# A change to a kernel

A Trainium2 kernel in raw Bass. Each change is traced through the code before it is run; then its result is given, and at the end why.

## The inputs

The reference program's inputs, by name, type and shape:

~~~text
L0_attn_x: float32 [1, 4096, 512]
L0_attn_w_qkv: float32 [1536, 512]
L0_attn_w_out: float32 [512, 512]
L0_attn_w_c1: float32 [128, 512]
L0_attn_w_c2: float32 [1, 128]
L0_ffn_w_gate: int8 [512, 2048]
L0_ffn_w_up: int8 [512, 2048]
L0_ffn_w_down: int8 [2048, 512]
L0_ffn_s_gate: float32 [2048]
L0_ffn_s_up: float32 [2048]
L0_ffn_s_down: float32 [512]
~~~

## The kernel

This version passes the check below. Parts that the changes do not touch are left out, as marked.

~~~python
from contextlib import ExitStack
import concourse.bass as bass
from concourse import mybir
F32 = mybir.dt.float32
F16 = mybir.dt.float16
BF16 = mybir.dt.bfloat16
I32 = mybir.dt.int32
ALU = mybir.AluOpType
ACT = mybir.ActivationFunctionType
AX = mybir.AxisListType
P = 128
EMB = 512
# ... lines 13 to 20 left out
KC = EMB // P
TILE = 512
NB = TILE // P
# ... lines 24 to 31 left out
def done(kind, instruction, steps=1):
    instruction.then_inc(kind[0], steps)
def wait(kind, eng, tile, n):
    sem, per_tile = kind
    value = tile * per_tile + (n + 1)
    if isinstance(value, int) and value <= 0:
        return
    eng.wait_ge(sem, value)
def free_view(ap, dims, offset=0):
    return bass.AP(ap.tensor, ap.offset + offset, [list(ap.ap[0])] + [list(d) for d in dims])
def build(nc, x, xT, w_qkvT, w_outT, w_gate, w_up, w_down, s_gate, s_up, s_down, rope, mask_mid, mask_first, unit,
# ... lines 43 to 45 left out
    S = x.shape[0]
    NT = S // TILE
    ctx = ExitStack()
    with ctx:
        def sb(name, shape, dt):
            return ctx.enter_context(nc.sbuf_tensor(name, shape, dt))
        def sem(name):
            return ctx.enter_context(nc.semaphore(name))
# ... lines 54 to 61 left out
        unit_rows = sb("unit_rows", [P, P], BF16)
        sdown = sb("sdown", [P, EMB], F32)
        tanh_scale = sb("tanh_scale", [P, STEPS], F32)
        fuse_scale = sb("fuse_scale", [P, STEPS], F32)
        largest = sb("largest", [P, 5], F32)
# ... lines 67 to 72 stand in the diff
        last_power = sb("last_power", [P, 1], F32)
        carry_scale = sb("carry_scale", [P, 1], F32)
# ... lines 75 to 78 left out
        xT_sb = sb("xT_sb", [P, NB, KC, P], F32)
# ... lines 80 to 89 left out
        x1 = sb("x1", [P, NB, EMB], F32)
# ... lines 91 to 130 left out
        bank = [ctx.enter_context(nc.psum_tensor(f"bank{i}", [P, 512], F32)) for i in range(8)]
        bank32 = [b[:, :] for b in bank]
        S_BANKS, O_BANK = (4, 6, 5), 7
# ... lines 134 to 139 left out
        DOWN_BANKS = (5, 7)
        FIRST_PARTS = (2, 2, 1, 1)
        LAST_HALVES = (slice(0, EMB // 2), slice(EMB // 2, EMB))
        LAST_BANKS = (6, 7)
        def ev(name, per_tile):
            return sem(name), per_tile
# ... lines 146 to 157 left out
        last_half_done = sem("last_half_done")
        last_half_read = sem("last_half_read")
# ... lines 160 to 177 left out
        w_summed = sem("w_summed")
# ... lines 179 to 183 left out
        first_qk_low = sem("first_qk_low")
# ... lines 185 to 194 left out
        down_read = ev("down_read", NB)
        ln2_chain = ev("ln2_chain", 4 * NB)
        y_ready = ev("y_ready", NB)
        proj_read = ev("proj_read", NB)
# ... lines 199 to 201 left out
        x1_moved = ev("x1_moved", NB)
        rstd2 = ev("rstd2", NB)
# ... lines 204 to 209 stand in the diff
        first_probsT_in = [sem(f"first_probsT_in{i}") for i in range(FIRST_TURNED)]
        first_qkT_in = [[sem(f"first_qkT_in{j}_{g}") for g in range(FIRST_PARTS[j])] for j in range(NB)]
        v_cross_in = [ev(f"v_cross_in{j}", 32) for j in range(NB)]
        x1T_in = [ev(f"x1T_in{i}", 32) for i in range(2)]
        xT_in = [ev(f"xT_in{j}", 16) for j in range(NB)]
        passed = sem("passed")
# ... lines 216 to 222 stand in the diff
        wq_even_in = [sem(f"wq_even_in{k}") for k in range(KC)]
        wq_odd_in, wv_in = sem("wq_odd_in"), sem("wv_in")
        setup = sem("setup")
        SETUP_MAXIMA = KC + 1 + NB + 2
        pool_setup = sem("pool_setup")
        v_setup = sem("v_setup")
        v_spread = sem("v_spread")
        V_SETUP_STEPS = 9
        next_xT_in = sem("next_xT_in")
        consts_ready = sem("consts_ready")
        sdown_scaled = sem("sdown_scaled")
        fuse_inverted = sem("fuse_inverted")
        raw_const = y[:, :, :].rearrange("p a n -> p (a n)")
        s_raw = ffn_tmp[:, 0, 0:2 * STEPS]
        def wait_qkT(eng, a, j):
            if isinstance(a, int) and a == 0:
                for half in range(FIRST_PARTS[j]):
                    eng.wait_ge(first_qkT_in[j][half], 32)
            else:
                wait(qkT_in[j], eng, a - 1, 31)
        def wait_qk_low(eng, a, j):
            if isinstance(a, int) and a == 0 and j < 2:
                eng.wait_ge(first_qk_low, j + 1)
            else:
                wait(qk_low, eng, a, j)
        def wait_x1T(eng, f, half):
            wait(x1T_in[half], eng, f, 31)
        def wait_xT(eng, a, j):
            wait(xT_in[j], eng, a, 15)
# ... lines 252 to 265 left out
        def x_quarters(i):
            low, high = slice(0, KC // 2), slice(KC // 2, KC)
            front, back = xT_sb[:, 2 * i, :, :], xT_sb[:, 2 * i + 1, :, :]
# ... lines 269 to 273 left out
        HALF_EMB = EMB // 2
        SWAPPED = 4 * P
        def o_quarters(i):
            front, back = (o_rows[:, 2 * i + b, :].rearrange("p (k t) -> p k t", k=KC) for b in range(2))
# ... lines 278 to 293 left out
        def o_kept_products(i):
            flat = (ffn_tmp[:, :, :].rearrange("p a n -> p (a n)"), probs[:, :, :, :].rearrange("p a h c -> p (a h c)"))
            first, third, fourth, second = [flat[part == 3 if i == 0 else part != 3][:, at * HALF_EMB:(at + 1) * HALF_EMB]
                                            for part, at in enumerate(((0, 1, 2, 0), (1, 2, 3, 3))[i])]
            return first, second, third, fourth
        def o_kept_rows(i):
            first, second, third, fourth = o_kept_products(i)
# ... lines 301 to 309 left out
        def wait_o_sum(eng, a, i, place):
            wait(o_summed, eng, a - 1, 8 * i + place[i])
# ... lines 312 to 322 left out
        def wait_probsT(eng, a, s, ffn):
            if ffn:
                wait(probsT_in[s % 4], eng, a - 1, 16 * (s // 4 + 1) - 1)
            else:
                eng.wait_ge(first_probsT_in[s % FIRST_TURNED], 16 * (s // FIRST_TURNED + 1))
        def wait_v_cross(eng, a, j):
            wait(v_cross_in[j], eng, a, 31)
# ... lines 330 to 335 left out
        def low_operands(j, i, ffn):
# ... lines 337 to 339 left out
            exact = free_view(rope_place(j, ffn)[2 * odd], [[HALF, HEADS], [0, 2], [1, HALF]], z * EMB // 2)
            high = free_view(qk_split[j % 2][:, z, 0, 0, part], [[P, HEADS], [0, 2], [1, HALF]])
            return qk_split[j % 2][:, z, :, twice, part], exact, high
        def probs_place(s, ffn):
# ... lines 344 to 349 stand in the diff
                body(t, True, True, True)
            body(NT - 1, True, True, False)
            body(NT, False, True, False)
        block = ctx.enter_context(nc.Block())
        @block.sync
        def _(sp):
            def load_xT(a, j, ffn=True):
                wait(*((pv_done, sp, a - 1, STEPS - 1) if ffn else (v_done, sp, a - 1, j)))
                src = xT.rearrange("(k p) s -> p k s", p=P)[:, :, bass.ds(a * TILE + j * P, P)]
                sp.dma_start(xT_sb[:, j, :, :], src).then_inc(xT_in[j][0], 16)
# ... lines 360 to 363 left out
            def turn_qk(a, j, sides=range(2)):
                if j == 2 and not (isinstance(a, int) and a == 0):
                    for half in range(2):
                        wait_x1T(sp, a - 1, half)
                        sp.sem_inc(passed, 1)
                if j < 2:
                    wait(x1_moved, sp, a - 1, 2 * j + 1)
                    sp.sem_inc(passed, 1)
                wait(qk_low, sp, a, j)
                sp.sem_inc(passed, 1)
# ... lines 374 to 376 left out
            def first_turn_qk(j):
                wait_qk_low(sp, 0, j)
                sp.sem_inc(passed, 1)
# ... lines 380 to 385 left out
            def first_turn_one(j, z):
# ... lines 387 to 390 left out
                sp.sem_inc(passed, 1)
                sp.dma_start_transpose(turned_block(z, j), split_flat[j % 2][:, z * HEADS * P:(z + 1) * HEADS * P])\
                    .then_inc(first_qkT_in[j][0], 16)
            def cross_v(a, j):
                wait(v_low, sp, a, j)
                for src, dst, b in ((slice(0, WINDOW), slice(WINDOW, P), j), (slice(WINDOW, P), slice(0, WINDOW), j + 1)):
                    sp.dma_start(v_cross[dst, b, :, :, :].rearrange("p h z d -> p (h z d)"),
                                 v_own[src, j, :, :, :].rearrange("p h z d -> p (h z d)")).then_inc(v_cross_in[j][0], 16)
            def load_rows(a, j):
                if j == 0:
                    wait(scores_done, sp, a, 2 * NG - 1)
                sp.dma_start(x_rows[:, j, :], x[bass.ds(a * TILE + j * P, P), :]).then_inc(rows_in, 16)
            def turn_probs(a, s, ffn):
# ... lines 404 to 410 stand in the diff
                sp.dma_start_transpose(probsT_place(s, ffn).rearrange("p z h c -> p (z h) c"),
                                       split_place(s, ffn).rearrange("p z h c -> p (z h c)"))\
                    .then_inc(probsT_in[s % 4][0] if ffn else first_probsT_in[s % FIRST_TURNED], 16)
            def turn_x1(f, j):
                wait(x1_low, sp, f, j)
                sp.sem_inc(passed, 1)
# ... lines 417 to 424 left out
            for src, dst in ((s_gate, s_raw[:, 0:STEPS]), (s_up, s_raw[:, STEPS:2 * STEPS])):
                sp.dma_start(dst, src).then_inc(const_in, 16)
# ... lines 427 to 432 left out
            sp.dma_start(sdown[:, :], s_down.to_broadcast([P, EMB])).then_inc(sdown_in, 16)
            sp.dma_start(wout[:, :, :], w_outT.rearrange("(k p) n -> p k n", p=P)).then_inc(wout_in, 16)
            sp.dma_start(x1[:, :, :], x[0:TILE, :].rearrange("(b p) n -> p b n", p=P)).then_inc(first_rows_in, 16)
            def first():
                a = 0
                for j in range(2):
                    first_turn_qk(j)
                for s in range(STEPS):
                    turn_probs(a, s, False)
                    if s == 4:
                        first_turn_one(3, 1)
                    if s in (0, 4, 6, 8):
                        cross_v(a, {0: 0, 4: 1, 6: 2, 8: 3}[s])
                    if s == 0:
                        load_xT(a + 1, 0, False)
                        first_turn_one(2, 0)
                        first_turn_one(2, 1)
                    if s == 3:
                        first_turn_one(3, 0)
                        load_xT(a + 1, 1, False)
                    if s == 9:
                        for j in range(2, NB):
                            load_xT(a + 1, j, False)
                    if s == 10:
                        load_tables(a + 1)
            def body(t, attn, ffn, more, first_x1=False):
                a, f = t, t - 1
                if attn:
                    turn_qk(a, 0)
                    if first_x1:
                        for j in range(NB):
                            turn_x1(f, j)
                    for j in range(1, NB - 1):
                        turn_qk(a, j)
                    for j in range(2):
                        cross_v(a, j)
                    for s in range(STEPS):
                        turn_probs(a, s, ffn)
                        if s < 2:
                            cross_v(a, NB - 2 + s)
                        if s in (3, 5):
                            turn_qk(a, NB - 1, (s // 2 - 1,))
                        if s in (6, 8, 10, 12):
                            load_rows(a, s // 2 - 3)
                    if more:
                        for j in range(NB):
                            load_xT(a + 1, j)
                        load_tables(a + 1)
                    wait(proj_done, sp, a, NB - 1)
                    sp.sem_inc(passed, 1)
                    for j in range(NB):
                        turn_x1(a, j)
            first()
            body(1, True, True, True, True)
            with sp.Fori(2, NT - 1) as t:
# ... lines 488 to 495 stand in the diff
            pool.wait_ge(setup, SETUP_MAXIMA)
            pool.partition_all_reduce(power[:, 0:2], largest[:, 0:2], P, bass.bass_isa.ReduceOp.absmax)\
                .then_inc(pool_setup, 1)
            pool.wait_ge(v_setup, 3)
            pool.partition_all_reduce(power[:, 2:5], largest[:, 2:5], P, bass.bass_isa.ReduceOp.absmax)\
# ... lines 501 to 506 left out
            def split_fuse(f, s):
# ... lines 508 to 523 stand in the diff
                sums = x_sums(1)
                front_low, front_high, back_low, back_high = x_quarters(1)
# ... lines 526 to 528 left out
                pool.tensor_tensor(sums[:, 0, :, :], back_low, back_high, ALU.add).then_inc(x_summed[0], 1)
# ... lines 530 to 577 left out
            def reload_columns(a):
                wait(proj_done, pool, a, NB - 1)
                pool.sem_inc(passed, 1)
# ... lines 581 to 600 left out
            def first():
                a, ffn = 0, False
                rope_sums(a, 2, ffn)
                for s in range(STEPS):
                    split_probs(a, s, ffn)
                    if s == 0:
                        split_low(a, 2, ffn)
                    if s == 2:
                        rope_sums(a, 3, ffn)
                    if s in (3, 4):
                        split_low(a, 3, ffn, range(2 * (s - 3), 2 * (s - 2)))
                    if s in (9, 10, 12):
                        sum_w({9: 0, 10: 1, 12: 2}[s])
                invert_deviation1(a, 0)
                sum_second_x()
                invert_deviation1(a, 1)
                for i in range(FIRST_TURNED):
                    pool.wait_ge(first_probsT_in[i], 16 * STEPS // FIRST_TURNED)
                wait(pv_done, pool, a, STEPS - 5)
                for src, dst in ((w_gate, wg), (w_up, wu)):
                    pool.dma_start(dst[:, :, :], src.rearrange("(k p) n -> p k n", p=P)).then_inc(wffn_in, 16)
                sum_w(3)
                split_low(a + 1, 0, True, range(2))
                invert_deviation1(a, 2)
                split_low(a + 1, 0, True, range(2, 4))
                for j in range(2):
                    keep_x1(a, j, ffn)
                invert_deviation1(a, 3)
                for j in range(2, NB):
                    keep_x1(a, j, ffn)
            def body(t, attn, ffn, more, loads=False):
                a, f = t, t - 1
                if attn:
                    for j in range(1, NB):
                        split_low(a, j, ffn)
                for s in range(STEPS):
                    if attn and s:
                        split_probs(a, s - 1, ffn)
                    if s:
                        split_fuse(f, s - 1)
                    if attn and 5 <= s < 9:
                        add_out_weights(a, f, s - 5)
                    if attn and 11 <= s < 15:
                        add_front_o(a, f, s - 11)
                    if loads and s in (6, 8, 10, 12):
                        if s == 6:
                            wait(qk_low, pool, 0, NB - 1)
                            pool.sem_inc(passed, 1)
                            wait(pv_done, pool, 0, STEPS - 1)
                        part = slice((s // 2 - 3) * STEPS // 4, (s // 2 - 2) * STEPS // 4)
                        pool.dma_start(wd[:, part, :], w_down.rearrange("(s p) n -> p s n", p=P)[:, part, :])\
                            .then_inc(wd_in, 16)
                if attn:
                    split_probs(a, STEPS - 1, ffn)
                split_fuse(f, STEPS - 1)
                if attn:
                    for j in range(NB):
# ... lines 658 to 671 stand in the diff
            body(1, True, True, True, True)
            with pool.Fori(2, NT - 1) as t:
                body(t, True, True, True)
            body(NT - 1, True, True, False)
            body(NT, False, True, False)
        @block.tensor
        def _(pe):
            def product(dst, pairs):
# ... lines 680 to 682 left out
            def qkv(j, part, dst, parts=range(KC)):
                cols = slice(part * EMB, (part + 1) * EMB)
# ... lines 685 to 687 left out
            def project_even(a, j, ffn, early=False, parts=range(KC)):
# ... lines 689 to 691 left out
                elif early:
                    wait(*((v_low, pe, a - 1, 2) if j == 0 else (proj_read, pe, a - 1, 0)))
                elif ffn:
                    wait(*((proj_read, pe, a - 1, 2 * j + 1) if j < 2 else (rope_read, pe, a, j - 2)))
# ... lines 696 to 702 left out
            def project_odd(a, j, ffn, early=False, parts=range(KC)):
                if parts[0] == 0 and early:
                    wait(*((v_low, pe, a - 1, 2) if j == 0 else (proj_read, pe, a - 1, 1)))
# ... lines 706 to 710 left out
            def project_pair(a, i, first=False):
# ... lines 712 to 719 left out
                if i == 0:
                    wait(proj_read, pe, a - 1, NB - 1)
                elif first:
                    wait(probs_ready, pe, a - 1, STEPS - 1)
                else:
                    wait(down_read, pe, a - 2, NB - 1)
                done(first_product, quarter(front_even, front_low, low_even))
                if first:
                    project_o(a - 1, NB - 1, False)
                    wait(proj_read, pe, a - 1, 2)
# ... lines 730 to 734 left out
                if first:
                    wait(proj_read, pe, a - 1, NB - 1)
# ... lines 737 to 757 left out
            def scores(a, s, ffn):
                b, g = s // NG, s % NG
                dst = s_bank(s, ffn)
# ... lines 761 to 791 left out
            def weigh_v(a, s, ffn):
# ... lines 793 to 801 left out
                dst = bank32[O_BANK][:, (s % 2) * 2 * P:(s % 2 + 1) * 2 * P]
# ... lines 803 to 810 left out
            def inner(w, s, dst, rows=slice(0, TILE)):
                cols = slice(s * P, (s + 1) * P)
# ... lines 813 to 820 left out
            def project_o_pair(a, i):
# ... lines 822 to 844 left out
                wait_o_sum(pe, a, i, SUM_SECOND)
                done(o_product, quarter(back_left, back_high, added_out(3)))
# ... lines 847 to 852 stand in the diff
                elif attn:
                    wait(*((probs_ready, pe, f + 1, STEPS - 1) if j == 0 else (o_kept, pe, f + 1, STEPS // 2 - 1)))
                else:
                    wait(down_read, pe, f - 1, j + 2)
# ... lines 857 to 859 left out
                ending = not attn and j == NB - 1
                for cols in LAST_HALVES if ending else (slice(0, EMB),):
                    dst = bank32[LAST_BANKS[LAST_HALVES.index(cols)] if ending else DOWN_BANKS[j % 2]]
# ... lines 863 to 877 left out
            def first():
                a, ffn = 0, False
                halves = (range(KC // 2), range(KC // 2, KC))
                warm_up()
                for j in range(2):
                    project_even(a, j, ffn)
                for j in range(2):
                    project_odd(a, j, ffn)
                project_even(a, 2, ffn)
                project_odd(a, 2, ffn)
                project_v(a, 0, ffn)
                scores(a, 0, ffn)
                scores(a, 1, ffn)
                project_even(a, 3, ffn)
                for s in range(2, STEPS):
                    scores(a, s, ffn)
                    if s >= 8:
                        weigh_v(a, s - 8, ffn)
                    if s in (2, 3):
                        project_odd(a, 3, ffn, parts=halves[s - 2])
                    if 4 <= s < 10:
                        project_v(a, s // 2 - 1, ffn, halves[s % 2])
                    if s in (10, 11):
                        project_even(a + 1, 0, True, True, halves[s - 10])
                    if s == 12:
                        project_o(a, 0, ffn)
                    if s in (13, 14):
                        project_odd(a + 1, 0, True, True, halves[s - 13])
                    if s == 15:
                        project_even(a + 1, 1, True, True, halves[0])
                for s in range(8, STEPS):
                    weigh_v(a, s, ffn)
                    if s == 8:
                        project_even(a + 1, 1, True, True, halves[1])
                    if s == 9:
                        project_o(a, 1, ffn)
                    if s == 11:
                        project_odd(a + 1, 1, True, True)
                    if s == 13:
                        project_o(a, 2, ffn)
                    if s == 14:
                        project_v(a + 1, 0, True)
                project_pair(a + 1, 1, True)
            def body(t, attn, ffn, more):
# ... lines 922 to 928 left out
                for s in range(STEPS):
                    gate_bank, up_bank = bank32[2 * (s % 2)], bank32[2 * (s % 2) + 1]
                    rows = slice(0, TILE)
                    if s == 0 and not attn:
                        wait(columns_in, pe, f - 1, 31)
                        wait(proj_read, pe, f, 1)
# ... lines 935 to 937 left out
                    if s == 0:
                        pe.wait_ge(wffn_in, 2 * 16)
                        for half in range(2):
                            wait_x1T(pe, f, half)
# ... lines 942 to 947 left out
                    elif s == 1:
                        wait(proj_read, pe, f, 3)
# ... lines 950 to 963 left out
                if attn:
                    project_o_pair(a, 0)
                    weigh_v(a, STEPS - 2, ffn)
                    weigh_v(a, STEPS - 1, ffn)
# ... lines 968 to 973 stand in the diff
                    project_v(a + 1, 0, ffn)
            bodies(pe, first, body)
        @block.scalar
        def _(act):
            def copy(dst, src, scale=1.0):
                return act.activation(dst, src, ACT.Copy, scale=scale)
# ... lines 980 to 1009 left out
                     v_cross[0:WINDOW, NB, :, :, :].rearrange("p h z d -> p (h z d)"), carry_scale[0:WINDOW, :])
# ... lines 1011 to 1017 stand in the diff
                wait(*((probs_low, act, a, STEPS - 2) if i else (fuse_low, act, a - 1, STEPS - 2)))
                done(o_first_kept, copy(o_kept_products(i)[0], o_places(i)[0]))
            def squares(dst, src, unused):
                act.activation(unused, src, ACT.Square, accum_out=dst).then_inc(v_setup, 1)
# ... lines 1022 to 1041 left out
            def first():
                a, ffn = 0, False
                act.wait_ge(wv_in, 16)
                squares(largest[:, 3:4], wqkv[:, :, 2 * EMB:], wd32[:, 0:KC * EMB].rearrange("p (k n) -> p k n", k=KC))
                act.wait_ge(next_xT_in, 16)
                squares(largest[:, 4:5], next_xT, wg[:, 0:2, :].rearrange("p k n -> p (k n)").bitcast(F32))
                split_high(a, 0, ffn)
                split_high(a, 1, ffn)
                exponentials(a, 0, ffn)
                exponentials(a, 1, ffn)
                keep_v(a, 0, ffn)
                keep_probs_high(a, 0, ffn)
                split_high(a, 2, ffn)
                for s in range(2, STEPS):
                    exponentials(a, s, ffn)
                    keep_probs_high(a, s - 1, ffn)
                    if s in (5, 7, 9):
                        keep_v(a, s // 2 - 1, ffn)
                    if s in (5, 6):
                        split_high(a, 3, ffn, range(2 * (s - 5), 2 * (s - 4)))
                keep_probs_high(a, STEPS - 1, ffn)
                split_high(a + 1, 0, True)
                for j in range(2):
                    split_x1_high(a, j, ffn)
                split_high(a + 1, 1, True)
                keep_first(a + 1, 1)
                carry_v(a + 1)
                for j in range(2, NB):
                    split_x1_high(a, j, ffn)
            def body(t, attn, ffn, more):
                a, f = t, t - 1
                if attn:
                    keep_v(a, 0, ffn)
                    split_high(a, 2, ffn)
                    keep_v(a, 1, ffn)
                    keep_v(a, 2, ffn)
                    split_high(a, 3, ffn)
                    exponentials(a, 0, ffn)
                    keep_v(a, NB - 1, ffn)
                    exponentials(a, 1, ffn)
                for s in range(STEPS):
                    if attn and s >= 2 and s % 2 == 0:
                        keep_probs_high(a, s - 1, ffn)
                    if attn and s >= 2:
                        exponentials(a, s, ffn)
                    if attn and s >= 2 and s % 2:
                        keep_probs_high(a, s - 1, ffn)
                    gate_tanh(f, s)
                    if attn and s - 1 in SPLIT_AT:
                        wait_qkT(act, a, 2 + SPLIT_AT.index(s - 1))
                    if attn and s == 0:
                        keep_probs_high(a, s, ffn)
                    if attn and s == 1:
                        wait(qk_low, act, a, NB - 1)
                    if s:
                        keep_fuse_high(f, s - 1)
                if attn:
                    keep_probs_high(a, STEPS - 1, ffn)
                keep_fuse_high(f, STEPS - 1)
                if attn:
                    for i in range(2):
                        keep_o_first(a, i)
                    for j in range(NB):
                        split_x1_high(a, j, ffn)
                for j in range(NB):
                    if more and j == 2:
# ... lines 1108 to 1121 stand in the diff
            bodies(act, first, body)
        @block.vector
        def _(dve):
# ... lines 1125 to 1151 left out
            def sum_second(a, i):
                first, second, fourth = kept_products(i)
# ... lines 1154 to 1156 left out
            def sum_fourth(a, i):
                first, second, fourth = kept_products(i)
# ... lines 1159 to 1161 left out
            def sum_back_odd(a, i):
                first, second, fourth = kept_products(i)
# ... lines 1164 to 1211 left out
            def sum_o_second(a, i):
                first, second, third, fourth = o_kept_products(i)
# ... lines 1214 to 1217 left out
            def sum_o_third(a, i):
                first, second, third, fourth = o_kept_products(i)
# ... lines 1220 to 1223 left out
            def sum_o_fourth(a, i):
                first, second, third, fourth = o_kept_products(i)
# ... lines 1226 to 1311 left out
            def moments(chain, tile, first, rows, i):
                done(chain, dve.bn_stats(stats[:, i, :], rows))
                wait(chain, dve, tile, first)
                dve.memset(wait_taker[:, :], 0.0)
                done(chain, dve.bn_aggr(mean_var[:, i, :], stats[:, i, :]))
                wait(chain, dve, tile, first + 1)
# ... lines 1318 to 1322 left out
            def start_x1(a, j, ffn):
                wait(proj_read, dve, a, j)
                moments(ln1_chain, a, 3 * j, rows_place(ffn)[:, j, :], j % 2)
            def finish_x1(a, j, ffn):
                wait(rstd1, dve, a, j)
                rows = rows_place(ffn)[:, j, :]
                done(x1_ready, dve.tensor_scalar(rows, rows, mean_var[:, j % 2, 0:1],
                                                  rstd[:, j % 2:j % 2 + 1], ALU.subtract, ALU.mult))
            def split_x1(a, j, ffn):
                wait(x1_high, dve, a, j)
# ... lines 1333 to 1362 stand in the diff
                wait(ln2_chain, dve, f, 4 * j + 1)
                dve.memset(wait_taker[:, :], 0.0)
                done(ln2_chain, dve.bn_aggr(mean_var[:, i, :], stats[:, 2:4, :].rearrange("p a n -> p (a n)")))
# ... lines 1366 to 1379 stand in the diff
                wait(probs_low, dve, a - 1, STEPS - 1)
                n = 8 * (a - 1)
                for i in range(2):
                    front_low, front_high, back_low, back_high = x_quarters(i)
                    done(x_summed, dve.tensor_tensor(x_sums(i)[:, 0, :, :], back_low, back_high, ALU.add))
# ... lines 1385 to 1395 left out
            def next_scales(a, ffn):
# ... lines 1397 to 1402 stand in the diff
                wait(scale_chain, dve, a, 1)
                done(scale_chain, dve.tensor_tensor(wider[:, :], big, last_power[:, :], ALU.max))
                wait(scale_chain, dve, a, 2)
                dve.tensor_copy(last_power[:, :], big)
                done(scale_chain, dve.tensor_tensor(new_scale[:, 0:1], wider[:, :], power[:, 1:2], ALU.mult))
                wait(scale_chain, dve, a, 3)
                dve.tensor_scalar(qk_scale[:, 2:3], new_scale[:, 0:1], new_scale[:, 0:1], SCALE, ALU.mult, ALU.mult)
# ... lines 1410 to 1437 left out
            def first_fuse_scales():
# ... lines 1439 to 1441 left out
                dve.reciprocal(fuse_inv[:, :], power[:, 2:3]).then_inc(fuse_inverted, 1)
# ... lines 1443 to 1448 left out
            def first():
# ... lines 1450 to 1510 left out
                split_x1(a, 3, ffn)
# ... lines 1512 to 1519 stand in the diff
                    for s in range(2):
# ... lines 1521 to 1532 left out
                if attn:
# ... lines 1534 to 1566 left out
                    if more:
# ... lines 1568 to 1570 left out
                        split_x1(a, j, ffn)
                start_y(f, 0)
# ... lines 1573 to 1584 stand in the diff
                    carry_keys(a + 1)
                    start_tables(a + 1)
                finish_y(f, NB - 1)
                if more:
# ... lines 1589 to 1593 left out
                    sum_back_odd(a + 1, 1)
                    rope_sums(a + 1, 1, True)
# ... lines 1596 to 1601 stand in the diff
                dve.tensor_scalar(power[:, 2:3], power[:, 2:3], 1e-12, None, ALU.max)
                dve.tensor_scalar(bits, bits, 1, EXPONENT_BITS, ALU.logical_shift_right, ALU.bitwise_and)\
                    .then_inc(v_setup, 1)
                dve.wait_ge(v_setup, 4)
                dve.tensor_scalar(roots, roots, 2.0 ** 64, 2.0 ** -40, ALU.mult, ALU.max).then_inc(v_setup, 1)
                dve.reciprocal(v_ratio[:, 0:1], power[:, 1:2]).then_inc(v_setup, 1)
            def first_v_scale():
                dve.wait_ge(v_setup, 6)
                dve.scalar_tensor_tensor(out=wider[:, :], in0=power[:, 3:4], scalar=0.125, in1=v_ratio[:, 0:1],
                                         op0=ALU.mult, op1=ALU.mult).then_inc(v_setup, 1)
                dve.wait_ge(v_setup, 7)
                dve.reciprocal(v_ratio[:, 1:2], wider[:, :])
                dve.tensor_scalar(v_ratio[:, 0:1], wider[:, :], 2.0 ** -PROB_BITS, None, ALU.mult).then_inc(v_setup, 1)
                dve.wait_ge(v_setup, 8)
                dve.tensor_tensor(v_scale[:, :], qk_scale[:, 0:2], v_ratio[:, :], ALU.mult).then_inc(v_setup, 1)
# ... lines 1617 to 1637 left out
            dve.tensor_reduce(part_max[:, KC:KC + 1], wqkv[:, :, EMB:2 * EMB], AX.XY, ALU.max,
                              apply_absolute_value=True).then_inc(setup, 1)
            for j in range(2, NB):
                x_maximum(j)
            dve.wait_ge(setup, SETUP_MAXIMA - 2)
# ... lines 1643 to 1651 stand in the diff
            dve.tensor_scalar(tanh_scale[:, :], s_raw[:, 0:STEPS], 0.5 / X1_SCALE, None, ALU.mult)
            dve.tensor_tensor(fuse_scale[:, :], s_raw[:, 0:STEPS], s_raw[:, STEPS:2 * STEPS], ALU.mult)\
                .then_inc(consts_ready, 1)
            dve.wait_ge(pool_setup, 2)
            big = power[:, 0:2]
            chained(dve.tensor_scalar(big, big, 1e-12, None, ALU.max))
            chained(dve.tensor_scalar(big.bitcast(I32), big.bitcast(I32), EXPONENT_BITS, None, ALU.bitwise_and))
            dve.tensor_copy(last_power[:, :], power[:, 0:1])
            chained(dve.tensor_scalar(power[:, 1:2], power[:, 1:2], 0.125, None, ALU.mult))
            chained(dve.tensor_tensor(qk_scale[:, 0:1], power[:, 0:1], power[:, 1:2], ALU.mult))
            dve.tensor_scalar(qk_scale[:, 2:3], qk_scale[:, 0:1], qk_scale[:, 0:1], SCALE, ALU.mult, ALU.mult)
            chained(dve.reciprocal(qk_scale[:, 1:2], qk_scale[:, 0:1]))
            dve.tensor_scalar(qk_scale[:, 3:4], qk_scale[:, 2:3], -1.0, None, ALU.mult)
# ... lines 1665 to 1671 stand in the diff
    import numpy as np
    import concourse.bacc as bacc
# ... lines 1674 to 1689 left out
    mask_mid = np.concatenate([window, window], axis=0).astype(np.float32)
    mask_first = np.concatenate([start, window], axis=0).astype(np.float32)
# ... lines 1692 to 1714 left out
~~~

## The check

Each version is built for the chip and then run in the instruction-level simulator with its race detector on. The run must end, and the outputs must be finite and agree with the reference within bounds. A version can fail by a data race, a semaphore race, a deadlock, NaN or inf, wrong values, a read of memory that it has not written, or a refusal by the build. The simulator fills memory that was never written with NaN and refuses most reads of bytes that still belong to an earlier tile. The race detector takes semaphore waits and drains, with what follows from them, as order. Queue order serves between TensorE's matmuls and transposes, except in the row-tile case below; on another engine it does not order a compute instruction's write after an earlier compute instruction's read, whatever the distance. It also counts as data races, when nothing orders them, two engines on one PSUM bank and 32-partition quadrant, reads included; two matmuls from different row tiles of one tiling mode into one bank and quadrant; and two Pool instructions in which different Q7 cores both read or both write the same 16 partitions, the cores being counted from each operand's start partition. A wait on an engine's compute instruction covers its earlier compute instructions. Most reads of SBUF or PSUM bytes last written under another tensor's name are refused, padding included.

## Change 1, to the kernel above

~~~diff
--- before.py
+++ after.py
@@ -67,6 +67,7 @@
         power = sb("power", [P, 5], F32)
         part_max = sb("part_max", [P, KC + 1], F32)
         x_max = sb("x_max", [P, NB], F32)
+        next_max = sb("next_max", [P, 1], BF16)
         qk_scale = sb("qk_scale", [P, 4], F32)
         new_scale = sb("new_scale", [P, 2], F32)
         wider = sb("wider", [P, 1], F32)
@@ -204,6 +205,7 @@
         rstd1 = ev("rstd1", NB)
         xmax_found = ev("xmax_found", 1)
         xmax_spread = ev("xmax_spread", 1)
+        xmax_read = ev("xmax_read", 1)
         scale_chain = ev("scale_chain", 8)
         qkT_in = [ev(f"qkT_in{j}", 32) for j in range(NB)]
         probsT_in = [ev(f"probsT_in{i}", 16 * STEPS // 4) for i in range(4)]
@@ -216,7 +218,7 @@
         tables_in = sem("tables_in")
         rows_in = sem("rows_in")
         first_rows_in = sem("first_rows_in")
-        y_moved = [sem(f"y_moved{i}") for i in range(2)]
+        y_moved = [sem(f"y_moved{j}") for j in range(NB)]
         wd_in = sem("wd_in")
         first_q_low = sem("first_q_low")
         wout_in, wffn_in, const_in, sdown_in = sem("wout_in"), sem("wffn_in"), sem("const_in"), sem("sdown_in")
@@ -344,6 +346,16 @@
             if ffn or s % 4 < 2:
                 return probs[:, s % 2, :, :]
             return ffn_tmp[:, s % 2, :].rearrange("p (h c) -> p h c", h=HG)
+        def halved_bodies(eng, first, front, back, body):
+            first()
+            front(1, True)
+            with eng.Fori(1, NT - 2) as t:
+                back(t, True)
+                front(t + 1, True)
+            back(NT - 2, True)
+            front(NT - 1, False)
+            back(NT - 1, False)
+            body(NT)
         def bodies(eng, first, body):
             first()
             with eng.Fori(1, NT - 1) as t:
@@ -404,7 +416,7 @@
                 wait(pv_done, sp, a, s - (4 if ffn else FIRST_TURNED))
                 sp.sem_inc(passed, 1)
                 if ffn and s in (2, 3):
-                    sp.wait_ge(y_moved[s - 2], ((a - 1) * (NB // 2) + 1) * 16)
+                    wait(ln2_chain, sp, a - 2, 4 * s)
                     sp.sem_inc(passed, 1)
                 wait(probs_low, sp, a, s)
                 sp.sem_inc(passed, 1)
@@ -488,8 +500,8 @@
                 body(t, True, True, True)
             body(NT - 1, True, True, False)
             body(NT, False, True, False)
-            for i in range(2):
-                sp.wait_ge(y_moved[i], 16 * (1 + NT * NB // 2))
+            for j in range(NB):
+                sp.wait_ge(y_moved[j], 16 * NT)
         @block.gpsimd
         def _(pool):
             pool.memset(half_power[:, :], -0.5).then_inc(pool_setup, 1)
@@ -508,16 +520,13 @@
                 wait(fuse_high, pool, f, s)
                 done(fuse_low, pool.tensor_tensor(fuse[:, s, 1, :], ffn_tmp[:, s % 2, :], fuse[:, s, 0, :],
                                                   ALU.subtract))
-            def spread_maximum(a):
-                wait(xmax_found, pool, a - 1, 0)
-                pool.sem_inc(passed, 1)
-                done(xmax_spread, pool.partition_all_reduce(power[:, 0:1], largest[:, 0:1], P,
-                                                            bass.bass_isa.ReduceOp.absmax))
             def keep_x1(a, j, ffn):
                 wait(x1_ready, pool, a, j)
                 if not ffn:
                     pool.sem_inc(x1_moved[0], 1)
                     return
+                pool.sem_inc(passed, 1)
+                pool.wait_ge(y_moved[j], a * 16)
                 pool.sem_inc(passed, 1)
                 done(x1_moved, pool.tensor_copy(x1[:, j, :], rows_place(ffn)[:, j, :]))
             def sum_second_x():
@@ -658,14 +667,13 @@
                         invert_deviation1(a, j)
                         if j == 1:
                             reload_columns(a)
-                    if more:
-                        spread_maximum(a)
                 for j in range(NB):
                     i = 2 + j % 2
                     wait(ln2_chain, pool, f, 4 * j + 3)
                     done(rstd2, pool.tensor_tensor(rstd[:, i:i + 1], mean_var[:, i, 1:2], half_power[:, :], ALU.pow))
-                    if attn:
-                        keep_x1(a, j, ffn)
+                    if attn and j >= 2:
+                        for kept in range(2 * j - 4, 2 * j - 2):
+                            keep_x1(a, kept, ffn)
                 if more:
                     split_low(a + 1, 0, ffn)
             first()
@@ -847,6 +855,11 @@
                 wait(added, pe, a - 1, 3)
                 wait_o_sum(pe, a, i, SUM_FOURTH)
                 done(proj_done, quarter(front_right, added_o(i, 3), high_right), 2)
+            def spread_maximum(a):
+                wait(xmax_found, pe, a - 1, 0)
+                wait(proj_read, pe, a, 1)
+                done(xmax_spread, pe.matmul(bank32[0][:, 0:P], free_view(next_max[:, :], [[0, P]]), unit_rows[:, :],
+                                            start=True, stop=True))
             def down(f, j, attn):
                 if j >= 2:
                     wait(down_read, pe, f, j - 2)
@@ -968,6 +981,8 @@
                     project_o_pair(a, 1)
                 for j in range(NB):
                     down(f, j, attn)
+                    if more and j == 1:
+                        spread_maximum(a)
                 if more:
                     for i in range(2):
                         project_pair(a + 1, i)
@@ -1011,7 +1026,7 @@
             def keep_first(a, i):
                 wait(first_product, act, a - 1, turn_of(i))
                 if i:
-                    act.wait_ge(y_moved[0], ((a - 1) * (NB // 2) + 1) * 16)
+                    wait(ln2_chain, act, a - 2, 4 * 2)
                 done(first_kept, copy(kept_products(i)[0], pair_banks(i)[0]))
             def keep_o_first(a, i):
                 wait(o_product, act, a - 1, 6 * i + O_FIRST)
@@ -1108,14 +1123,14 @@
                         keep_first(a + 1, 0)
                     wait(y_ready, act, f, j)
                     dst = out[bass.ds(f * TILE + j * P, P), :]
-                    act.dma_start(dst, y[:, j % 2, :]).then_inc(y_moved[j % 2], 16)
+                    act.dma_start(dst, x1[:, j, :]).then_inc(y_moved[j], 16)
                 if more:
                     keep_first(a + 1, 1)
                     split_high(a + 1, 0, ffn)
                     carry_v(a + 1)
                     split_high(a + 1, 1, ffn)
-            act.dma_start(raw_const[:, 0:P], mask_first).then_inc(y_moved[0], 16)
-            act.dma_start(raw_const[:, P:2 * P], mask_mid).then_inc(y_moved[1], 16)
+            act.dma_start(raw_const[:, 0:P], mask_first).then_inc(const_in, 16)
+            act.dma_start(raw_const[:, P:2 * P], mask_mid).then_inc(const_in, 16)
             act.dma_start(raw_const[:, 2 * P:3 * P], unit).then_inc(const_in, 16)
             act.wait_ge(consts_ready, 1)
             copy(warm[:, :], tanh_scale[:, 0:1])
@@ -1333,30 +1348,31 @@
                 done(x1_low, dve.scalar_tensor_tensor(out=x1_split[:, j, 1, :], in0=rows_place(ffn)[:, j, :], scalar=X1_SCALE,
                                                        in1=x1_split[:, j, 0, :], op0=ALU.mult, op1=ALU.subtract))
             def start_y(f, j):
-                rows_y, i = y[:, j % 2, :], 2 + j % 2
+                scaled, rows_y, i = y[:, j % 2, :], x1[:, j, :], 2 + j % 2
                 wait(down_done, dve, f, j)
-                dve.wait_ge(y_moved[j % 2], (f * (NB // 2) + (j // 2 + 1)) * 16)
-                done(down_read, dve.tensor_tensor(rows_y, bank32[DOWN_BANKS[j % 2]], sdown[:, :], ALU.mult))
+                if j >= 2:
+                    wait(ln2_chain, dve, f, 4 * (j - 2))
+                done(down_read, dve.tensor_tensor(scaled, bank32[DOWN_BANKS[j % 2]], sdown[:, :], ALU.mult))
                 if j == 0:
                     wait(x1_moved, dve, f, NB - 1)
                 wait(down_read, dve, f, j)
-                done(ln2_chain, dve.tensor_tensor(rows_y, rows_y, x1[:, j, :], ALU.add))
+                done(ln2_chain, dve.tensor_tensor(rows_y, scaled, rows_y, ALU.add))
                 wait(ln2_chain, dve, f, 4 * j)
                 moments(ln2_chain, f, 4 * j + 1, rows_y, i)
             def start_last_y(f):
                 j = NB - 1
                 i = 2 + j % 2
-                dve.wait_ge(y_moved[j % 2], (f * (NB // 2) + (j // 2 + 1)) * 16)
+                wait(ln2_chain, dve, f, 4 * (j - 2))
                 for half, cols in enumerate(LAST_HALVES):
-                    rows_y = y[:, j % 2, cols]
+                    scaled, rows_y = y[:, j % 2, cols], x1[:, j, cols]
                     if half == 0:
                         dve.wait_ge(last_half_done, 1)
                     else:
                         wait(down_done, dve, f, j)
-                    dve.tensor_tensor(rows_y, bank32[LAST_BANKS[half]][:, cols], sdown[:, cols], ALU.mult)\
+                    dve.tensor_tensor(scaled, bank32[LAST_BANKS[half]][:, cols], sdown[:, cols], ALU.mult)\
                         .then_inc(last_half_read, 1)
                     dve.wait_ge(last_half_read, 2 * half + 1)
-                    dve.tensor_tensor(rows_y, rows_y, x1[:, j, cols], ALU.add).then_inc(last_half_read, 1)
+                    dve.tensor_tensor(rows_y, scaled, rows_y, ALU.add).then_inc(last_half_read, 1)
                     dve.wait_ge(last_half_read, 2 * half + 2)
                     last = dve.bn_stats(stats[:, 2 + half, :], rows_y)
                 done(ln2_chain, last, 2)
@@ -1366,14 +1382,14 @@
                 wait(ln2_chain, dve, f, 4 * j + 2)
                 done(ln2_chain, dve.tensor_scalar(mean_var[:, i, 1:2], mean_var[:, i, 1:2], EPS, None, ALU.add))
             def finish_y(f, j):
-                rows_y, i = y[:, j % 2, :], 2 + j % 2
+                rows_y, i = x1[:, j, :], 2 + j % 2
                 wait(rstd2, dve, f, j)
                 done(y_ready, dve.tensor_scalar(rows_y, rows_y, mean_var[:, i, 0:1], rstd[:, i:i + 1],
                                                  ALU.subtract, ALU.mult))
             def tile_maximum(a):
                 for j in range(NB):
                     wait_xT(dve, a + 1, j)
-                done(xmax_found, dve.tensor_reduce(largest[:, 0:1], xT_sb[:, :, :, :].rearrange("p j k t -> p (j k t)"),
+                done(xmax_found, dve.tensor_reduce(next_max[:, :], xT_sb[:, :, :, :].rearrange("p j k t -> p (j k t)"),
                                                    AX.X, ALU.max, apply_absolute_value=True))
             def sum_x(a, f):
                 wait(fuse_low, dve, f, STEPS - 1)
@@ -1397,6 +1413,8 @@
                 big, bits = power[:, 0:1], power[:, 0:1].bitcast(I32)
                 if ffn:
                     wait(xmax_spread, dve, a - 1, 0)
+                    done(xmax_read, dve.tensor_reduce(big, bank32[0][:, 0:P], AX.X, ALU.max))
+                    wait(xmax_read, dve, a - 1, 0)
                 done(scale_chain, dve.tensor_scalar(big, big if ffn else power[:, 4:5], 1e-12, None, ALU.max))
                 wait(scale_chain, dve, a, 0)
                 done(scale_chain, dve.tensor_scalar(bits, bits, EXPONENT_BITS, None, ALU.bitwise_and))
@@ -1512,8 +1530,8 @@
                 rope_front(a + 1, 1)
                 rope_back(a + 1, 1)
                 rope_sums(a + 1, NB - 1, True)
-            def body(t, attn, ffn, more):
-                a, f = t, t - 1
+            def front(t, more, attn=True):
+                a, f, ffn = t, t - 1, True
                 if attn:
                     for j in range(2):
                         split_v(a, j, ffn)
@@ -1573,12 +1591,13 @@
                 if more:
                     sum_x(a + 1, f)
                     next_scales(a, ffn)
-                for j in range(1, NB if attn else NB - 1):
+                for j in range(1, NB - 1):
                     start_y(f, j)
                     finish_y(f, j - 1)
-                if not attn:
-                    start_last_y(f)
-                    finish_y(f, NB - 2)
+            def back(t, more):
+                a, f, ffn = t, t - 1, True
+                start_y(f, NB - 1)
+                finish_y(f, NB - 2)
                 if more:
                     sum_second(a + 1, 0)
                     sum_fourth(a + 1, 0)
@@ -1596,6 +1615,11 @@
                     rope_front(a + 1, 1)
                     rope_back(a + 1, 1)
                     rope_sums(a + 1, NB - 1, True)
+            def last_body(t):
+                front(t, False, False)
+                start_last_y(t - 1)
+                finish_y(t - 1, NB - 2)
+                finish_y(t - 1, NB - 1)
             def first_v_bounds():
                 roots, bits = power[:, 3:5], power[:, 3:5].bitcast(I32)
                 dve.wait_ge(v_spread, 1)
@@ -1643,9 +1667,7 @@
             dve.tensor_reduce(largest[:, 0:1], x_max[:, :], AX.X, ALU.max).then_inc(setup, 1)
             dve.tensor_reduce(largest[:, 1:2], part_max[:, :], AX.X, ALU.max).then_inc(setup, 1)
             count[0] += 2
-            dve.wait_ge(const_in, 3 * 16)
-            for i in range(2):
-                dve.wait_ge(y_moved[i], 16)
+            dve.wait_ge(const_in, 5 * 16)
             dve.tensor_copy(mask_start[:, :], raw_const[:, 0:P])
             dve.tensor_copy(mask_tile[:, :], raw_const[:, P:2 * P])
             dve.tensor_copy(unit_rows[:, :], raw_const[:, 2 * P:3 * P])
@@ -1665,7 +1687,7 @@
             dve.wait_ge(consts_ready, 1)
             dve.tensor_reduce(largest[:, 2:3], fuse_scale[:, :], AX.X, ALU.max,
                               apply_absolute_value=True).then_inc(v_setup, 1)
-            bodies(dve, first, body)
+            halved_bodies(dve, first, front, back, last_body)
 _OUT = (1, 4096, 512)
 def kernel(L0_attn_x, L0_attn_w_qkv, L0_attn_w_out, L0_attn_w_c1, L0_attn_w_c2, L0_ffn_w_gate, L0_ffn_w_up,
            L0_ffn_w_down, L0_ffn_s_gate, L0_ffn_s_up, L0_ffn_s_down):
~~~

### Trace

1. The diff in order.
 - New SBUF `next_max` [P,1] BF16; new event `xmax_read`.
 - `y_moved` grows from two semaphores to four, one per block j.
 - New `halved_bodies`: the DVE loop is rotated into `front`/`back`.
 - `turn_probs` and `keep_first` wait on `ln2_chain` instead of `y_moved`.
 - SP's final wait becomes four waits of 16*NT.
 - Pool loses `spread_maximum`; `keep_x1` gains a wait on `y_moved[j]`, and its calls move to j=2 and j=3.
 - PE gains `spread_maximum`: a matmul into bank 0, after `down(f,1)`.
 - ACT stores `x1[:, j, :]` instead of `y`; the mask loads now count on `const_in`.
 - `start_y`, `start_last_y` and `finish_y` use `y` as scratch and `x1` in place.
 - `tile_maximum` writes `next_max`; `next_scales` reduces bank 0 into `power[:, 0:1]`.
 - Setup waits `const_in` for 5*16.

2. Rotated loop. NT = 4096/512 = 8. `front(1)`; then t=1..5 does `back(t)`, `front(t+1)`, so fronts reach 6; then `back(6)`, `front(7, False)`, `back(7, False)`, `last_body(8)`. The old form ran t=1..6, then 7, then 8. Each front is followed by its own back. `front` starts y blocks 0, 1 and 2 and finishes 0 and 1; `back` starts 3, finishes 2 and, after the sums, 3. `last_body` runs `front(8, False, False)`, `start_last_y(7)`, then finishes 2 and 3. Nothing is lost or doubled, and `a`, `f`, `ffn` are bound in both halves.

3. Setup counts. `const_in` receives s_gate, s_up, mask_first, mask_mid and unit: 5*16 = 80, and DVE waits for 80. This is the full sum, so no partial fill from another DMA can meet it. The old waits on the masks at a=1 vanish: `wait(ln2_chain, sp, -1, 8)` gives -16+9 = -7 and returns. `raw_const` in `y` is read by DVE copies before `consts_ready`, which ACT waits for; SP's first transpose in body 1 is far behind products of that setup. No gap appears there.

4. Does `ln2_chain` really cover the scratch? Per tile it has 16 steps: 4j add, 4j+1 bn_stats, 4j+2 bn_aggr, 4j+3 add EPS. The last read of `y[:,0]` is the j=2 add, index 8; of `y[:,1]`, the j=3 add, index 12. SP for s=2 and s=3 waits indices 8 and 12 of tile a-2: at a=2 the values are 9 and 13. `keep_first(a+1,1)` gets index 8 of tile f: value 16f+9, the last read of `y[:,0]`, the same slot that the old `y_moved[0]` wait named. Both match.

5. Scratch reuse on DVE itself, since queue order does not order a write after a read there. j=2 waits index 0 and j=3 waits index 4, the adds of the same slot. For j=0 and 1 DVE already waited indices 8 and 12 of the previous tile inside `start_y`. `start_last_y` waits index 4, the j=1 add on `y[:,1]`. Covered.

6. `x1` as output buffer. At f=0 `x1` holds the first tile's rows in place. ACT's `split_x1_high` reads are covered by DVE's `wait(x1_high, dve, a, j)` in `split_x1`; DVE's own x1_low reads precede many waits. Later `start_y(f,0)` waits `x1_moved(f,3)`. The ACT store waits `y_ready`. Pool's overwrite `keep_x1(a,j)` waits `y_moved[j] >= 16a`; stores f=0..a-1 give exactly a increments. At a=1 that is 16, at a=7, 112. The end waits 128 = 8 stores. The next store on one semaphore needs `x1_moved`, which needed the previous count, so two DMAs never share it in flight.

7. Can Pool's new waits close a cycle? Pool: rstd2(0), rstd2(1), rstd2(2), keep 0, keep 1, rstd2(3), keep 2, keep 3. `y_moved[0]` needs `finish_y(f,0)`, after `start_y(f,1)`, needing rstd2(0). `y_moved[1]` needs `finish_y(f,1)`, after `start_y(f,2)`, needing rstd2(1). Both are given before keep 0. `y_moved[2]` needs `start_y(f,3)` and ACT's `keep_first(a+1,0)`, which waits for PE's pair product behind `down(f,3)`; none printed needs Pool's later work. `y_moved[3]` needs `finish_y(f,3)` after `sum_second(a+1,0)`, `sum_fourth(a+1,0)`, `carry_keys` and `start_tables`. The bodies of those four are left out, so whether one waits for `x1_moved(a,3)` or `qk_low(a+1,0)` is not visible. No printed line closes a ring.

8. PE `spread_maximum`. Stationary `free_view(next_max, [[0, P]])` makes lhsT[k,m] = max_k; with identity `unit_rows` the output row is every partition's maximum, and the DVE reduce over 128 columns gives the global one on each partition. BF16 rounding may lift the exponent by one power; only the exponent is kept and it is a scale. 512 bytes fit one bank, start=True overwrites, both operands are BF16, and the output is fp32 PSUM. The reduce takes a maximum, so no sum is kept in low precision.

9. Bank 0 conflicts. Before: `wait(proj_read, pe, a, 1)`; the existing s=0 gate product in the non-attention body uses the same event for banks 0 and 1, and s=1 uses index 3 for banks 2 and 3. After: who keeps `project_pair(a+1,0)` off bank 0 while DVE reduces? Nothing on PE waits `xmax_read`. PE runs `down(f,3)` first, with `wait(down_read, pe, f, 1)`; that increment is `start_y(f,1)`, later on DVE than `next_scales`, so it covers the reduce. `down(f,2)` itself uses bank 5. Ordered.

10. Spread cycle? `next_scales` waits `xmax_spread`, issued after `down(f,1)`; down 0 and 1 wait on probs and o_kept, already passed. `tile_maximum` precedes `next_scales`, as the old Pool path required. Counts: body a waits value a for found, spread and read; one increment each. Rewriting `next_max` follows DVE's `xmax_spread` wait; rewriting `power[:,0:1]` follows the `scale_chain` index 3 wait, which covers the `last_power` copy.

11. Weaker cover from rstd2. Formerly `rstd2(f,2)` covered keep_x1 0 and 1, and `rstd2(f,3)` covered 0 to 2; now they cover none and 0 to 1. If a left-out DVE write into the `rows_place(True)` bytes leaned on that, it would race. The printed reuses are explicit: `turn_qk` waits `x1_moved(a-1, 2j+1)`, and `load_rows` sits behind `scores_done`, itself behind those turns. The places of `kept_products` are left out.

12. Weighing. Every printed count and hazard closes. The riskiest new access is the DVE read of bank 0 against the following pair products, closed by `wait(down_read, pe, f, j - 2)` at j=3. What stays open is the later keep_x1 copies against unseen lines, as a race or a ring. The forecast is a pass.

Verdict before the run: it passes the check (chance of passing: 75 in 100).

### Result

The version passed the check. It also gave the right result on a Trainium2 chip.

## Why change 1 passed

A near version failed with a semaphore race:

~~~text
SemaphoreRace: Activation (I-5688) increments semaphore 199:y_moved0 from 32 to 48 and is not ordered after Pool (I-1008)'s wait for it >= 32, which can be met by Activation (I-5668) (incremented it to 32) and also by this update: on hardware the wait may pass after either.
~~~

From that version to this one:

~~~diff
--- before.py
+++ after.py
@@ -219,5 +219,5 @@
         rows_in = sem("rows_in")
         first_rows_in = sem("first_rows_in")
-        y_moved = [sem(f"y_moved{i}") for i in range(2)]
+        y_moved = [sem(f"y_moved{j}") for j in range(NB)]
         wd_in = sem("wd_in")
         first_q_low = sem("first_q_low")
@@ -501,6 +501,6 @@
             body(NT - 1, True, True, False)
             body(NT, False, True, False)
-            for i in range(2):
-                sp.wait_ge(y_moved[i], 16 * (1 + NT * NB // 2))
+            for j in range(NB):
+                sp.wait_ge(y_moved[j], 16 * NT)
         @block.gpsimd
         def _(pool):
@@ -527,5 +527,5 @@
                     return
                 pool.sem_inc(passed, 1)
-                pool.wait_ge(y_moved[j % 2], ((a - 1) * (NB // 2) + j // 2 + 2) * 16)
+                pool.wait_ge(y_moved[j], a * 16)
                 pool.sem_inc(passed, 1)
                 done(x1_moved, pool.tensor_copy(x1[:, j, :], rows_place(ffn)[:, j, :]))
@@ -1124,5 +1124,5 @@
                     wait(y_ready, act, f, j)
                     dst = out[bass.ds(f * TILE + j * P, P), :]
-                    act.dma_start(dst, x1[:, j, :]).then_inc(y_moved[j % 2], 16)
+                    act.dma_start(dst, x1[:, j, :]).then_inc(y_moved[j], 16)
                 if more:
                     keep_first(a + 1, 1)
@@ -1130,6 +1130,6 @@
                     carry_v(a + 1)
                     split_high(a + 1, 1, ffn)
-            act.dma_start(raw_const[:, 0:P], mask_first).then_inc(y_moved[0], 16)
-            act.dma_start(raw_const[:, P:2 * P], mask_mid).then_inc(y_moved[1], 16)
+            act.dma_start(raw_const[:, 0:P], mask_first).then_inc(const_in, 16)
+            act.dma_start(raw_const[:, P:2 * P], mask_mid).then_inc(const_in, 16)
             act.dma_start(raw_const[:, 2 * P:3 * P], unit).then_inc(const_in, 16)
             act.wait_ge(consts_ready, 1)
@@ -1668,7 +1668,5 @@
             dve.tensor_reduce(largest[:, 1:2], part_max[:, :], AX.X, ALU.max).then_inc(setup, 1)
             count[0] += 2
-            dve.wait_ge(const_in, 3 * 16)
-            for i in range(2):
-                dve.wait_ge(y_moved[i], 16)
+            dve.wait_ge(const_in, 5 * 16)
             dve.tensor_copy(mask_start[:, :], raw_const[:, 0:P])
             dve.tensor_copy(mask_tile[:, :], raw_const[:, P:2 * P])
~~~

The easiest place to break was the store semaphore. Stores now read `x1` directly, and the old DVE wait on `y_moved[j % 2]` in `start_y` is gone. In the passing kernel that wait kept store j=2 behind the arrival of store j=0: at f=0, j=2 it asked for 32.

The near version dropped it but still used two semaphores. The mask load took `y_moved0` to 16, and store j=0 took it to 32. Pool's `keep_x1` at a=1, j=0 waited for (0 + 0 + 2) * 16 = 32. The next increment, 32 to 48, is store j=2, and nothing placed it after that wait, as the message says. On the chip a DMA adds its 16 in parts, so parts of j=2 could fill the count while j=0 is unfinished. The Trainium skill's page on DMA states this for two DMAs in flight on one semaphore; the message states the checker's form of it.

Now store j of tile f has its own `y_moved[j]`, and Pool waits for `a * 16`. The next store on it needs `y_ready`, behind `wait(x1_moved, dve, f, NB - 1)`, behind Pool's copies, which follow that wait. Moving the masks to `const_in` lets each count start at 0: 16 at a=1, 112 at a=7, 128 at the end.

The trace in hindsight. The forecast was right. Step 6 decided it: one semaphore per block, the counts 16, 112 and 128, and the chain through `x1_moved` that keeps two stores of one semaphore from being in flight together. Step 12 ranked the bank 0 read as the riskiest access, while the near version's failure lay in the counts of step 6.

Steps 7 and 11 left doubts on left-out lines, a ring through the sums and a weaker cover from `rstd2`; step 10's order of `tile_maximum` before `next_scales`, and step 8's identity in `unit_rows`, also rest on such lines. The pass settles the ring and the race for the simulator; the chip run shows only that its result was right.

To carry over. When a change drops a wait that stood between two DMAs counting on one semaphore, check that each later increment is still ordered after every wait for the earlier value or after the increments that the wait counts, or that each DMA in flight has its own semaphore.
